# A change to a kernel

A Trainium2 kernel in raw Bass. Each change is traced through the code before it is run; then its result is given, and at the end why.

## The inputs

From the reference program:

~~~python
kernel_name = 'mk_seq_postln_d1_jaxref_r2_db3043'
_drawn_inputs = setup_inputs
def setup_inputs(seed: int=0):
    np.random.seed(seed)
    _w = jnp.asarray
    def _L0_attn_setup():
        import jax, jax.numpy as jnp
        import numpy as np
        import math
        D_MODEL = 512
        NHEAD = 16
        M = 128
        D_K = D_MODEL // NHEAD
        EPS = 1e-06
        def create_orf(key, d_k, m):
            k1, k2 = jax.random.split(key)
            n_blocks = math.ceil(m / d_k)
            blocks = jax.random.normal(k1, (n_blocks, d_k, d_k), dtype=jnp.float32)
            q, _ = jnp.linalg.qr(blocks)
            scale = jnp.linalg.norm(jax.random.normal(k2, (m, d_k), dtype=jnp.float32), axis=1)
            return scale[:, None] * q.reshape(-1, d_k)[:m]
        def feature_map(x, orf):
            m, d_k = orf.shape
            proj = x @ orf.T / d_k ** 0.25
            norm = jnp.sum(x * x, axis=-1, keepdims=True) / (2.0 * math.sqrt(d_k))
            return (jnp.exp(proj - norm) + EPS) / math.sqrt(m)
        key = jax.random.key(seed)
        ks = jax.random.split(key, 10)
        s = 1.0 / math.sqrt(D_MODEL)
        inp = {'x': jax.random.normal(ks[0], (4, 2048, D_MODEL), dtype=jnp.float32)}
        names = ['q', 'k', 'v', 'o']
        for i, n in enumerate(names):
            inp[f'W{n}'] = jax.random.uniform(ks[1 + 2 * i], (D_MODEL, D_MODEL), dtype=jnp.float32, minval=-s, maxval=s)
            inp[f'b{n}'] = jax.random.uniform(ks[2 + 2 * i], (D_MODEL,), dtype=jnp.float32, minval=-s, maxval=s)
        inp['orf'] = create_orf(ks[9], D_K, M)
        return inp
    _L0_attn_in = _L0_attn_setup()
    def _L0_ffn_setup():
        import jax, jax.numpy as jnp
        import numpy as np
        EPS = 1e-05
        @jax.custom_vjp
        def ste_quantize(w):
            scale = jnp.maximum(jnp.mean(jnp.abs(w)), EPS)
            return jnp.clip(jnp.round(w / scale), -1.0, 1.0)
        def _ste_fwd(w):
            return (ste_quantize(w), None)
        def _ste_bwd(_, g):
            return (g,)
        ste_quantize.defvjp(_ste_fwd, _ste_bwd)
        key = jax.random.key(seed)
        k1, k2 = jax.random.split(key)
        x = jax.random.normal(k1, (8, 4096, 512), dtype=jnp.float32)
        weight = jax.random.normal(k2, (512, 512), dtype=jnp.float32) * 0.02
        return {'x': x, 'weight': weight}
    _L0_ffn_in = _L0_ffn_setup()
    _d = {'L0_attn_x': _L0_attn_in['x'], 'L0_attn_Wq': _L0_attn_in['Wq'], 'L0_attn_bq': _L0_attn_in['bq'], 'L0_attn_Wk': _L0_attn_in['Wk'], 'L0_attn_bk': _L0_attn_in['bk'], 'L0_attn_Wv': _L0_attn_in['Wv'], 'L0_attn_bv': _L0_attn_in['bv'], 'L0_attn_Wo': _L0_attn_in['Wo'], 'L0_attn_bo': _L0_attn_in['bo'], 'L0_attn_orf': _L0_attn_in['orf'], 'L0_ffn_weight': _L0_ffn_in['weight']}
    _x0 = _d['L0_attn_x']
    _d['L0_attn_x'] = jax.random.normal(jax.random.fold_in(jax.random.key(seed), 1), (8, 1024, 512), dtype=_x0.dtype)
    del _x0
    return _d
def setup_inputs(seed=0):
    import zlib
    import numpy as np
    out = dict(_drawn_inputs(seed))
    spreads = {}
    factors = {}
    for name, (base, spread) in spreads.items():
        noise = np.random.default_rng([zlib.crc32(name.encode()), seed]).standard_normal(out[name].shape)
        drawn = base * np.exp(spread * noise) if base else spread * noise
        out[name] = jnp.asarray(drawn.astype(out[name].dtype))
    for name, factor in factors.items():
        out[name] = (out[name] * factor).astype(out[name].dtype)
    return out
~~~

## The kernel

This version passes the check below. Parts that the changes do not touch are left out, as marked.

~~~python
import math
from contextlib import ExitStack
import concourse.bass as bass
from concourse import mybir
F32, F32R = mybir.dt.float32, mybir.dt.float32r
ACT, ALU = mybir.ActivationFunctionType, mybir.AluOpType
B, L, D, H, DH, M = 8, 1024, 512, 16, 32, 128
P = 128
KT = D // P
TT = L // P
HG = 4
NG = H // HG
NU = 2 * NG
HALF = L // 2
EPS, LN_EPS, W_EPS = 1e-6, 1e-5, 1e-5
C_EXP = DH ** -0.25
A_SQ = math.sqrt(1.0 / (2.0 * math.sqrt(DH)) / C_EXP)
NR = 2 * HG
QK = 3 * DH + NR
KK = 2 * DH + NR
def is_key(u):
    return u % 2 == 0
def unit_stages(b, u):
    g = u // 2
    def later(k):
        n = NU * b + u + k
        return (n // NU, n % NU) if n < NU * B else None
    def project(unit, h, part):
        return [("P", *unit, h, part)] if unit else []
    def take(kind, unit, h):
        return [(kind, *unit, h)] if unit else []
    def f(*tiles):
        return [("F", b, u, n) for n in tiles]
    def xt(*tiles):
        return [("XT", b + 1, t) for t in tiles] if b + 1 < B else []
    two, three = later(2), later(3)
    p = [project(two, 0, 1), project(two, 1, 0), project(two, 1, 1), project(three, 0, 0)]
    s0, s1, l0, l1 = (take(kind, two, h) for kind in "SL" for h in range(2))
    lift = [("LIFT", *two)] if two else []
    if is_key(u):
        st = [[("ST", b - 1, t)] if u == 0 and b else [] for t in (TT - 2, TT - 1)]
        seq = f(0, 1) + st[0] + p[0] + p[1] + s0 + [("G", b, g, 0), ("G", b, g, 1)] + f(2, 3) + st[1] + l0
        seq += p[2] + [("G", b, g, 2), ("G", b, g, 3)] + f(4, 5) + p[3] + s1 + [("G", b, g, 4), ("G", b, g, 5)]
        seq += f(6, 7) + l1 + lift
        if u == 0 and b == 0:
            seq += [("WF", b)]
        if u == 2 and b + 1 < B:
            seq += [("LX", b + 1, t) for t in range(4)]
        return seq
    norm = [("N", *later(1))] if later(1) else []
    kv = [("G", b, g, 6), ("G", b, g, 7)] + norm
    if u < NU - 1:
        seq = f(0, 1) + p[0]
        if u == NU - 3:
            seq += xt(0) + kv + f(2, 3) + [("KVT", b, g)] + p[1] + s0 + l0 + xt(1, 2, 3)
            seq += [("LX", b + 1, t) for t in range(4, TT) if b + 1 < B]
        else:
            seq += kv + f(2, 3) + [("KVT", b, g)] + p[1] + s0 + l0
        seq += [("GG", b, g, 0), ("R", b, g, 0)] + f(4, 5) + p[2] + f(6, 7) + p[3]
        seq += xt(4) + s1 + l1 + xt(5, 6, 7) if u == NU - 3 else s1 + l1
        seq += [("GG", b, g, 1), ("N", *two)] + lift
        if u == NU - 3:
            seq += [("LR", b, t) for t in range(4)]
        return seq + [("R", b, g, 1)]
    v0 = [("V", b + 1, 0)] if two else []
    seq = f(0, 1) + p[0] + kv + f(2, 3) + [("KVT", b, g)] + p[1] + s0 + l0 + [("GG", b, g, 0), ("R", b, g, 0, 0)]
    seq += f(4, 5) + p[2] + f(6, 7) + s1 + l1 + [("A", b, 0), ("A", b, 1)] + v0 + [("R", b, g, 0, 1), ("GG", b, g, 1)]
    return seq + [("LR", b, t) for t in range(4, TT)]
def output_stages(b):
    more = b + 1 < B
    def v(t):
        return [("V", b + 1, t)] if more else []
    seq = [("O", b, 0), ("LN", b, 0), ("A", b, 2), ("R", b, NG - 1, 1, 0), ("O", b, 1), ("LN", b, 1), ("Y", b, 0), ("A", b, 3)]
    seq += [("O", b, 2), ("YT", b, 0), ("LN", b, 2), ("Y", b, 1)] + v(1) + [("R", b, NG - 1, 1, 1), ("FF", b, 0), ("YT", b, 1)]
    for t in range(3, TT):
        seq += ([("A", b, t + 1)] if t + 1 < TT else []) + [("O", b, t), ("LN", b, t), ("Y", b, t - 1), ("ST", b, t - 3)]
        seq += [("FF", b, t - 2)] + v(t - 1) + [("YT", b, t - 1)]
        if t == 4 and more:
            seq += [("N", b + 1, 1)]
    seq += [("Y", b, TT - 1)] + v(TT - 1) + [("FF", b, TT - 2), ("ST", b, TT - 3), ("YT", b, TT - 1)]
    if more:
        return seq + [("P", b + 1, 2, 0, 0), ("FF", b, TT - 1), ("LIFT", b + 1, 1), ("NL", b + 1)]
    return seq + [("FF", b, TT - 1), ("ST", b, TT - 2), ("ST", b, TT - 1)]
def projected(u, h):
    return [("P", 0, u, h, 0), ("P", 0, u, h, 1), ("S", 0, u, h), ("L", 0, u, h)]
def first(kind, *tiles):
    return [(kind, 0, t) for t in tiles]
PROLOGUE = first("W", 0) + first("LW", 1) + first("XT", 0, 1, 2, 3) + first("V", 0) + first("W", 1) + first("LW", 2)
PROLOGUE += first("XT", 4) + first("V", 1) + first("XT", 5, 6, 7) + first("V", 2) + [("C", 0, 0)] + first("V", 3) + [("C", 0, 1)]
PROLOGUE += projected(0, 0) + projected(0, 1) + [("LIFT", 0, 0)] + first("W", 2) + first("V", 4) + [("N", 0, 0)]
PROLOGUE += projected(1, 0) + first("V", 5) + projected(1, 1) + [("LIFT", 0, 1), ("N", 0, 1), ("NL", 0)] + first("V", 6)
PROLOGUE += [("BO", 0)] + first("W", 3) + first("LW", 3) + first("V", 7) + [("P", 0, 2, 0, 0), ("WA", 0)]
SCHEDULE = list(PROLOGUE)
for _b in range(B):
    for _u in range(NU):
        SCHEDULE += unit_stages(_b, _u)
    SCHEDULE += output_stages(_b)
RING = {"V": "pj", "P": "pj", "O": "pj", "FF": "pj", "F": "ft", "YT": "ft", "N": "nb"}
RING_SIZE = {"pj": 2, "ft": 2, "nb": 1}
def bank_uses(seq):
    at = {stage: n for n, stage in enumerate(seq)}
    last = {ring: [(-1, None)] * size for ring, size in RING_SIZE.items()}
    held, out = {}, []
    for n, stage in enumerate(seq):
# ... lines 105 to 121 left out
def attention_kernel(nc, x, xt, wq, wk, wv, wo, wff, bias, bo, orf, out):
# ... lines 123 to 126 left out
    with ctx:
        def sb(name, shape, dt=F32):
            return ctx.enter_context(nc.sbuf_tensor(name, shape, dt))
        def sem(name):
            return ctx.enter_context(nc.semaphore(name))
        WH = {w: sb(f"W{w}_hi", [P, KT, D], F32R) for w in "qkvo"}
        WL = {w: sb(f"W{w}_lo", [P, KT, D], F32R) for w in "qkvo"}
        WT3 = sb("W_ternary", [P, KT, D], F32R)
        XH, XL = sb("x_hi", [P, KT, L], F32R), sb("x_lo", [P, KT, L], F32R)
        VA = sb("values_then_attention", [P, TT, D])
        ST = sb("stacks", [P, 2, 4 * L], F32R)
        EH, EL = sb("unit_hi", [P, 2, L], F32R), sb("unit_lo", [P, 2, L], F32R)
        SQ = sb("squares", [P, L])
        FE = sb("features", [P, 4, HG, M + 1])
        XR = sb("rows", [P, 4, D])
        BO = sb("out_bias", [P, D])
        ident = sb("ident", [P, P])
        WQS = sb("orf_query", [P, HG, M], F32R)
        MA = sb("orf_key_a", [P, 2 * M], F32R)
        MB = sb("orf_key_b", [P, 2, 2 * M], F32R)
        NP_ = sb("norm_columns", [P, DH])
        ones = sb("ones", [P, P])
        KVS = sb("kv_ksum", [P, 2, 2 * P])
        KVT = sb("kv_ksum_t", [P, 2 * P])
        NH, NN = sb("norm_hi", [P, 2 * P], F32R), sb("norm_rows", [P, 2 * P], F32R)
        DR = sb("den", [P, 2, HALF])
        cols = sb("cols", [P, 128])
        def col(a, n=1):
            return cols[:, a:a + n]
        BC, ABC, BVC = col(0, NU), col(NU, NU), col(2 * NU, KT)
        NEGM, EPSL, EXPO, EV = col(20), col(21), col(22), col(23)
        WSUM, SC, HS, NHS = col(24), col(25), col(26), col(27)
        RSUM, CC = col(28, 2 * NG), col(36, 2 * NG)
        stats = sb("stats", [P, 2, 4, 12])
        def ln(kind, t, a, n=1):
            return stats[:, kind, t % 4, a:a + n]
        PS = [ctx.enter_context(nc.psum_tensor(f"ps{i}", [P, 512], F32)) for i in range(8)]
        BANKS = {"pj": PS[0:2], "ft": PS[2:4], "nb": PS[4:5]}
        ND, DN = PS[5:7], PS[7]
        class Signal:
            def __init__(self, name, per, credit=0, step=1):
                self.sem, self.per, self.credit, self.step = sem(name), per, credit, step
            def nth(self, batch, k):
                return (self.credit + k + batch * self.per) * self.step
# ... lines 171 to 189 left out
        KEY_LIFTS, QUERY_LIFTS = 10, 12
# ... lines 191 to 193 left out
        def unit_lifted(eng, b, u):
            sig, count = lifted[u % 2], (KEY_LIFTS if is_key(u) else QUERY_LIFTS) * (u // 2 + 1)
            eng.wait_ge(sig.sem, sig.nth(b, count))
        def norms_lifted(eng, b, u):
            if u < 0:
                if b:
                    eng.wait_ge(n_lifted[1].sem, n_lifted[1].nth(b, 0))
            elif u == 0:
                eng.wait_ge(n_first.sem, n_first.nth(b, 4))
            else:
                eng.wait_ge(n_lifted[u % 2].sem, n_lifted[u % 2].nth(b, 4 * ((u + 1) // 2)))
        def lift_norms(queue, wait, sig, b, u):
            slot = ST[:, u % 2, :].bitcast(F32)
            wait(v_n.sem, v_n.nth(b, 2 * u + 2))
            for c in range(4):
                src = NN[DH * c:DH * c + NR, :].bitcast(F32).unsqueeze(1)
                if is_key(u):
                    dst = slot[2 * DH:2 * DH + NR, 2 * L:4 * L].rearrange("p (a t) -> p a t", a=2)
                    n = 2
                else:
                    dst = slot[3 * DH:3 * DH + NR, :].rearrange("p (a t) -> p a t", a=HG)
                    n = HG
                queue.dma_start(dst[:, :, 256 * c:256 * (c + 1)], src.broadcast_to([NR, n, 256])).then_inc(sig.sem, 16)
        s_ld, s_k, s_act, s_pool = (sem(n) for n in ("setup_loaded", "setup_consts", "setup_w_hi", "setup_ones"))
        s_wlo, s_chain, s_cols, s_orf = (sem(n) for n in ("setup_w_lo", "setup_chain", "setup_columns", "setup_orf"))
        s_bvo, s_bo, s_abs, s_sum, s_tern = (sem(n) for n in (
            "setup_bias_product", "setup_bias", "setup_w_abs", "setup_w_sum", "setup_ternary"))
        s_pin = sem("carries_a_wait")
        s_wv = [sem(f"setup_wv{k}") for k in range(KT)]
        s_w = [sem(f"setup_w_{w}") for w in "kqof"]
        staged_a = FE[:].rearrange("p a h m -> p (a h m)")[:, 0:KT * D].rearrange("p (k o) -> p k o", k=KT)
        raw = {"v": staged_a, "k": XR[:, :, :], "q": staged_a, "o": XR[:, :, :]}
        raw_ff = XR[:, :, :]
        orf_t = DR[:, 1, 0:P]
        bv_rep = DR[:, 0, :]
        lo_rows = KVT[:, 0:4 * HG]
        masks = KVS[:, 0:2, :].rearrange("p a (b m) -> p (a b) m", m=M)
        def x_stage(b, t):
            flat = XR[:, t % 4, :] if b else VA[:, t, :]
            return flat.rearrange("p (k c) -> p k c", k=KT)
        def x_rows(t):
            return XR[:, t, :].rearrange("p (a m) -> p a m", a=HG) if t < 4 else FE[:, t - 4, :, 0:M]
# ... lines 236 to 250 left out
        BANKING = bank_uses(SCHEDULE)
        def steps():
            for stage, (bank, old) in zip(SCHEDULE, BANKING):
                ps = None if bank is None else BANKS[RING.get(stage[0], "pj")][bank]
                yield stage[0], stage[1], stage[2:], ps, old
        block = ctx.enter_context(nc.Block())
        @block.sync
        def _(sp):
            def by_chunk(w):
                return w.rearrange("p (k o) -> p k o", k=KT)
            def load_x(b, t):
                sp.dma_start(x_stage(b, t), xt_tiles[b, t]).then_inc(d_xl[t].sem, 16)
# ... lines 263 to 269 left out
            for sig in lifted:
                sp.sem_inc(sig.sem, sig.credit * sig.step)
            def wait(semaphore, value):
                sp.wait_ge(semaphore, value)
                sp.sem_inc(s_pin, 1)
            def load_rows(b, t):
                sp.dma_start(x_rows(t), x_tiles[b, t].rearrange("p (a m) -> p a m", a=HG)).then_inc(d_xr[t].sem, 16)
            for kind, b, at, _, _ in steps():
                if kind == "LW":
                    n = at[0]
                    if n < 3:
                        wait(s_wlo, 4 * n)
                    else:
                        wait(s_wlo, 16)
                        wait(s_bvo, 1)
                    dst, src = ((raw["q"], wq), (raw["o"], wo), (raw_ff, wff))[n - 1]
                    sp.dma_start(dst, by_chunk(src)).then_inc(s_w[n], 16)
                elif kind == "LX":
                    t = at[0]
                    if t < 4:
                        wait(d_st[t].sem, d_st[t].nth(b - 1, 0))
                        if b == 1:
                            wait(s_tern, 1)
                    else:
                        wait(v_xlo.sem, v_xlo.nth(b, t - 3))
                    load_x(b, t)
                elif kind == "LR":
                    t = at[0]
                    if t >= 4:
                        wait(t_gg.sem, t_gg.nth(b, 2 * NG))
                    elif b + 1 < B:
                        wait(v_xlo.sem, v_xlo.nth(b + 1, t + 5))
                    else:
                        wait(d_st[t].sem, d_st[t].nth(b, 0))
                    load_rows(b, t)
                elif kind == "LIFT":
                    u = at[0]
                    slot = ST[:, u % 2, :].bitcast(F32)
                    hi, lo, sig = EH[:, u % 2, :].bitcast(F32), EL[:, u % 2, :].bitcast(F32), lifted[u % 2]
                    wait(t_f.sem, t_f.nth(b, 8 * (u - 1)))
                    if u == 1:
                        wait(t_ff.sem, t_ff.nth(b, 0))
                    wait(a_p.sem, a_p.nth(b, 4 * u + 3))
                    for h in range(HG):
                        src = hi[DH * h:DH * (h + 1), :]
# ... lines 315 to 320 left out
                    if is_key(u):
                        for p in range(2):
                            sp.dma_start(slot[0:2 * DH, L * (2 + p):L * (3 + p)],
                                         hi[2 * DH * p:2 * DH * (p + 1), :]).then_inc(sig.sem, 16)
                    wait(v_plo.sem, v_plo.nth(b, 2 * u + 2))
                    for h in range(HG):
                        r, c = (2 * DH * (h % 2) + DH, L * (h // 2)) if is_key(u) else (DH, L * h)
                        sp.dma_start(slot[r:r + DH, c:c + L], lo[DH * h:DH * (h + 1), :]).then_inc(sig.sem, 16)
                elif kind == "N" and at[0] == 0:
                    lift_norms(sp, wait, n_first, b, 0)
        @block.gpsimd
        def _(pool):
            filled = [1]
            def fill_where(t, base, pattern, cm, fill):
                pool.wait_ge(s_k, filled[0])
                filled[0] += 1
                nc.gpsimd.affine_select(out=t, in_=t, compare_op=ALU.not_equal, fill=fill, base=base,
                                        pattern=pattern, channel_multiplier=cm).then_inc(s_k, 1)
# ... lines 339 to 364 left out
            def layer_scale(k, b, t):
                pool.wait_ge(v_ln[k].sem, v_ln[k].nth(b, 5 * t + 5))
                nc.gpsimd.tensor_tensor(ln(k, t, 10), ln(k, t, 8), EXPO, ALU.pow).then_inc(g_ln[k].sem, 1)
                pool.wait_ge(g_ln[k].sem, g_ln[k].nth(b, 2 * t + 1))
                nc.gpsimd.tensor_tensor(ln(k, t, 11), ln(k, t, 9), ln(k, t, 10), ALU.mult).then_inc(g_ln[k].sem, 1)
            def wait(semaphore, value):
                pool.wait_ge(semaphore, value)
                pool.sem_inc(s_pin, 1)
            for kind, b, at, _, _ in steps():
                t = at[0] if at else 0
                if kind == "N" and t > 1:
                    lift_norms(pool, wait, n_lifted[t % 2], b, t)
                elif kind == "NL":
                    wait(t_ff.sem, t_ff.nth(b, 0))
                    lift_norms(pool, wait, n_lifted[1], b, 1)
                elif kind == "A":
                    pool.wait_ge(d_xr[t].sem, d_xr[t].nth(b, 1))
                    if b == 0 and t == 0:
                        pool.wait_ge(s_bo, 1)
                    nc.gpsimd.tensor_tensor(x_rows(t), x_rows(t), BO[:, :].rearrange("p (a m) -> p a m", a=HG), ALU.add).then_inc(g_xb.sem, 1)
                elif kind == "LN":
                    layer_scale(0, b, t)
# ... lines 387 to 389 left out
        def _(act):
# ... lines 391 to 394 left out
            act.dma_start(BC, bias[:, 0:NU]).then_inc(s_ld, 16)
            act.dma_start(BVC, bias[:, NU:NU + KT]).then_inc(s_ld, 16)
            act.dma_start(orf_t, orf).then_inc(s_ld, 16)
            act.dma_start(BO[:, :], bo.unsqueeze(0).broadcast_to([P, D])).then_inc(s_ld, 16)
            def split_hi(b, t):
                act.wait_ge(v_a.sem, v_a.nth(b, 6 + t // 4) + t % 4 // 2 + 1)
                if t < 2:
                    act.wait_ge(t_f.sem, t_f.nth(b, 8 * NU))
                else:
                    act.wait_ge(t_o.sem, t_o.nth(b, t - 1))
                nc.scalar.activation(ST[:, 1, D * (t % 2):D * (t % 2 + 1)], VA[:, t, :], ACT.Copy).then_inc(a_ahi.sem, 1)
            def apply_norm(k, b, t):
                act.wait_ge(g_ln[k].sem, g_ln[k].nth(b, 2 * t + 2))
                row = XR[:, t % 4, :]
                nc.scalar.activation(row, row, ACT.Identity, scale=ln(k, t, 10), bias=ln(k, t, 11))\
                    .then_inc((a_y, a_out)[k].sem, 1)
            for kind, b, at, ps, _ in steps():
                u = at[0] if at else 0
                if kind == "W":
                    if u:
                        act.wait_ge(s_w[u - 1], 16)
                    for k in range(KT):
                        if u == 0:
                            act.wait_ge(s_wv[k], 16)
                        w = "vkqo"[u]
                        nc.scalar.activation(WH[w][:, k, :], raw[w][:, k, :], ACT.Copy).then_inc(s_act, 1)
                elif kind == "WA":
                    act.wait_ge(s_w[3], 16)
                    nc.scalar.activation(WT3[:].rearrange("p k o -> p (k o)"), raw_ff.rearrange("p k o -> p (k o)"), ACT.Abs,
                                         accum_out=WSUM).then_inc(s_abs, 1)
                elif kind == "XT":
                    act.wait_ge(d_xl[u].sem, d_xl[u].nth(b, 1))
                    if b:
                        act.wait_ge(t_p.sem, t_p.nth(b - 1, 2 * NU - 1 + u // 4))
                    nc.scalar.activation(XH[:, :, P * u:P * (u + 1)], x_stage(b, u), ACT.Copy).then_inc(a_xhi.sem, 1)
                elif kind == "V":
                    act.wait_ge(t_v.sem, t_v.nth(b, u + 1))
                    act.wait_ge(v_alo.sem, v_alo.nth(b, u + 1 - TT))
                    nc.scalar.activation(VA[:, u, :], ps[:, :], ACT.Copy).then_inc(a_v.sem, 1)
                elif kind == "S":
# ... lines 435 to 445 left out
                elif kind == "F":
# ... lines 447 to 453 left out
                    elif is_key(v):
                        act.wait_ge(t_g.sem, t_g.nth(b, 4 * v + r + 1))
                        act.wait_ge(v_ks.sem, v_ks.nth(b, 7 * (v // 2) + max(r, 1)))
                    else:
                        act.wait_ge(t_gg.sem, t_gg.nth(b, v - 1 + r // 4 + 1))
                    nc.scalar.activation(FE[:, n % 4, :, 0:M], ps[:, :].rearrange("p (a m) -> p a m", a=HG),
                                         ACT.Exp, scale=C_EXP).then_inc(a_exp.sem, 1)
                elif kind == "G" and at[1] == 7:
                    kv = ND[0]
                    act.wait_ge(t_g.sem, t_g.nth(b, 8 * u + 8))
                    nc.scalar.activation(EV, kv[:, M:M + 1], ACT.Copy, scale=EPS).then_inc(a_kc.sem, 1)
                    act.wait_ge(t_kvt.sem, t_kvt.nth(b, u))
                    act.wait_ge(a_kc.sem, a_kc.nth(b, 3 * u + 1))
                    if b == 0 and u == 0:
                        act.wait_ge(s_cols, 1)
                    nc.scalar.activation(KVT[:, 0:M], kv[:, 0:M], ACT.Identity, bias=EV,
                                         accum_out=RSUM[:, 2 * u:2 * u + 1]).then_inc(a_kc.sem, 1)
                    nc.scalar.activation(KVT[:, M:2 * M], kv[:, 2 * M:3 * M], ACT.Identity, bias=EPSL,
                                         accum_out=RSUM[:, 2 * u + 1:2 * u + 2]).then_inc(a_kc.sem, 1)
                elif kind == "GG":
                    g, h = u, at[1]
# ... lines 475 to 478 left out
                    nc.scalar.activation(DR[:, h, :], DN[:, :], ACT.Identity,
                                         bias=CC[:, 2 * g + 1:2 * g + 2]).then_inc(a_den.sem, 1)
                elif kind == "A":
                    split_hi(b, u)
# ... lines 483 to 494 left out
        def _(dve):
            for sig in (v_a, v_alo, v_ylo, v_ln[0], v_ln[1]):
                dve.sem_inc(sig.sem, sig.credit * sig.step)
            chain = [0]
            def link(ins):
                chain[0] += 1
                ins.then_inc(s_chain, 1)
                dve.wait_ge(s_chain, chain[0])
            def constant_columns():
                dve.wait_ge(s_k, 8)
                nc.vector.reduce_sum(NEGM, lo_rows, axis=mybir.AxisListType.X)
                dve.wait_ge(s_ld, 16 * 4)
                nc.vector.tensor_scalar(ABC, BC, A_SQ, None, ALU.mult)
                for k in range(KT):
                    last = nc.vector.tensor_scalar(bv_rep[:, P * k:P * (k + 1)], ones[:, :], BVC[:, k:k + 1], None, ALU.mult)
                last.then_inc(s_cols, 1)
            def constant_rows():
# ... lines 512 to 519 left out
                for h in range(HG):
                    r = slice(2 * DH, 3 * DH)
                    nc.vector.tensor_tensor(WQS[r, h, :], wT[r, 0:M], rounded[r, :].bitcast(F32), ALU.subtract)
                for p in range(2):
                    for a in range(2):
                        r = slice(DH * a, DH * (a + 1))
                        nc.vector.tensor_tensor(MB[r, p, M * a:M * (a + 1)], wT[r, 0:M], rounded[r, :].bitcast(F32), ALU.subtract)
                nc.vector.tensor_copy(WQS[3 * DH:QK, :, :], masks[3 * DH:QK])
                last = nc.vector.tensor_copy(MB[2 * DH:KK, :, :].rearrange("p a (b m) -> p (a b) m", b=2), masks[2 * DH:KK])
                last.then_inc(s_orf, 1)
            def ternary():
                dve.wait_ge(s_sum, 1)
                link(nc.vector.tensor_scalar(SC, ND[1][:, 0:1], 1.0 / (D * D), W_EPS, ALU.mult, ALU.max))
                link(nc.vector.tensor_scalar(HS, SC, 0.5, None, ALU.mult))
                link(nc.vector.tensor_scalar(NHS, SC, -0.5, None, ALU.mult))
                below = DR[:, 1, :]
                for k in range(KT):
                    link(nc.vector.tensor_scalar(below, raw_ff[:, k, :], NHS, None, ALU.is_lt))
                    ins = nc.vector.scalar_tensor_tensor(out=WT3[:, k, :], in0=raw_ff[:, k, :], scalar=HS, in1=below,
                                                         op0=ALU.is_gt, op1=ALU.subtract)
                    if k + 1 < KT:
                        link(ins)
                ins.then_inc(s_tern, 1)
            def layer_stats(k, b, t, source):
                sig, row, n = v_ln[k], XR[:, t % 4, :], 5 * t
                source().then_inc(sig.sem, 1)
                dve.wait_ge(sig.sem, sig.nth(b, n + 1))
                nc.vector.bn_stats(ln(k, t, 0, 6), row).then_inc(sig.sem, 1)
                dve.wait_ge(sig.sem, sig.nth(b, n + 2))
                dve.sem_inc(s_pin, 1)
                nc.vector.bn_aggr(ln(k, t, 6, 2), ln(k, t, 0, 6)).then_inc(sig.sem, 1)
                dve.wait_ge(sig.sem, sig.nth(b, n + 3))
                nc.vector.tensor_scalar(ln(k, t, 8), ln(k, t, 7), LN_EPS, None, ALU.add).then_inc(sig.sem, 1)
                nc.vector.tensor_scalar(ln(k, t, 9), ln(k, t, 6), -1.0, None, ALU.mult).then_inc(sig.sem, 1)
            def add_features(b, g, r):
                if r == 0:
                    return
                dve.wait_ge(a_exp.sem, a_exp.nth(b, 16 * g + r + 1))
                total = DR[:, 0, :].rearrange("p (a m) -> p a m", a=HG)
                if r == 1:
                    dve.wait_ge(v_a.sem, v_a.nth(b, max(2 * g - 1, 0)))
                    ins = nc.vector.tensor_tensor(total, FE[:, 0, :, 0:M], FE[:, 1, :, 0:M], ALU.add)
                else:
                    dve.wait_ge(v_ks.sem, v_ks.nth(b, 7 * g + r - 1))
                    ins = nc.vector.tensor_tensor(total, total, FE[:, r % 4, :, 0:M], ALU.add)
                ins.then_inc(v_ks.sem, 1)
            def split_lo(b, t):
                dve.wait_ge(a_ahi.sem, a_ahi.nth(b, t + 1))
                nc.vector.tensor_tensor(ST[:, 1, 1024 + D * (t % 2):1024 + D * (t % 2 + 1)], VA[:, t, :],
                                        ST[:, 1, D * (t % 2):D * (t % 2 + 1)].bitcast(F32), ALU.subtract).then_inc(v_alo.sem, 1)
            for kind, b, at, ps, _ in steps():
                u = at[0] if at else 0
                if kind == "W":
                    for k in range(KT):
                        w = "vkqo"[u]
                        dve.wait_ge(s_act, 4 * u + k + 1)
                        nc.vector.tensor_tensor(WL[w][:, k, :], raw[w][:, k, :], WH[w][:, k, :].bitcast(F32),
                                                ALU.subtract).then_inc(s_wlo, 1)
                elif kind == "C":
                    (constant_columns, constant_rows)[u]()
                elif kind == "BO":
                    dve.wait_ge(s_bvo, 1)
                    nc.vector.tensor_tensor(BO[:, :], DN[:, :], BO[:, :], ALU.add).then_inc(s_bo, 1)
                elif kind == "WF":
                    ternary()
                elif kind == "XT":
                    dve.wait_ge(a_xhi.sem, a_xhi.nth(b, u + 1))
                    c = slice(P * u, P * (u + 1))
                    nc.vector.tensor_tensor(XL[:, :, c], x_stage(b, u), XH[:, :, c].bitcast(F32),
                                            ALU.subtract).then_inc(v_xlo.sem, 1)
                elif kind == "L":
                    h, half = at[1], slice(HALF * at[1], HALF * (at[1] + 1))
                    dve.wait_ge(a_p.sem, a_p.nth(b, 2 * (2 * u + h) + 2))
                    if h == 0:
                        unit_lifted(dve, b, u - 2)
                    nc.vector.scalar_tensor_tensor(out=EL[:, u % 2, half], in0=ps[:, :], scalar=BC[:, u:u + 1],
                                                   in1=EH[:, u % 2, half].bitcast(F32), op0=ALU.add,
                                                   op1=ALU.subtract).then_inc(v_plo.sem, 1)
                elif kind == "N":
                    dve.wait_ge(t_n.sem, t_n.nth(b, u + 1))
                    norms_lifted(dve, b, u - 1)
                    nc.vector.tensor_copy(NH[:, :], ps[:, 0:256]).then_inc(v_n.sem, 1)
                    dve.wait_ge(v_n.sem, v_n.nth(b, 2 * u + 1))
                    nc.vector.scalar_tensor_tensor(out=NN[:, :], in0=NH[:, :].bitcast(F32), scalar=NEGM,
                                                   in1=ps[:, 0:256], op0=ALU.mult, op1=ALU.add).then_inc(v_n.sem, 1)
                elif kind == "KVT":
                    dve.wait_ge(t_kvt.sem, t_kvt.nth(b, u + 1))
                    nc.vector.tensor_copy(KVS[:, u % 2, :], DN[:, 0:2 * P]).then_inc(v_kvc.sem, 1)
                elif kind == "F" and is_key(u):
                    add_features(b, u // 2, at[1])
                elif kind == "G" and at[1] == 7:
                    dve.wait_ge(a_kc.sem, a_kc.nth(b, 3 * u + 3))
                    nc.vector.tensor_scalar(CC[:, 2 * u:2 * u + 2], RSUM[:, 2 * u:2 * u + 2], EPS, None,
                                            ALU.mult).then_inc(v_c.sem, 1)
                elif kind == "R":
                    g, h = u, at[1]
# ... lines 616 to 621 left out
                    nc.vector.scalar_tensor_tensor(
                        out=VA[:, 4 * h + t0:4 * h + t1, P * g:P * (g + 1)],
                        in0=ND[h][:, P * t0:P * t1].rearrange("p (t c) -> p t c", c=P),
                        scalar=CC[:, 2 * g:2 * g + 1], in1=den.rearrange("p (t c) -> p t c", c=P),
                        op0=ALU.add, op1=ALU.mult).then_inc(v_a.sem, len(parts))
                elif kind == "A":
                    split_lo(b, u)
# ... lines 629 to 636 left out
                elif kind == "YT":
                    dve.wait_ge(a_yhi.sem, a_yhi.nth(b, u + 1))
                    nc.vector.tensor_tensor(ST[:, 1, 2560:3072], ps[:, :], ST[:, 1, 2048:2560].bitcast(F32),
                                            ALU.subtract).then_inc(v_ylo.sem, 1)
                elif kind == "FF":
                    dve.wait_ge(t_ff.sem, t_ff.nth(b, u + 1))
# ... lines 643 to 646 left out
        def _(pe):
# ... lines 648 to 650 left out
            def products(out, terms):
                for n, (a, b) in enumerate(terms):
                    last = mm(out, a, b, start=(n == 0), stop=(n == len(terms) - 1))
                return last
            for kind, b, at, ps, old in steps():
                u = at[0] if at else 0
                if old is not None:
                    sig, value = old_bank(old)
                    pe.wait_ge(sig.sem, value)
                if kind == "BO":
                    pe.wait_ge(s_cols, 1)
                    pe.wait_ge(s_w[2], 16)
                    for k in range(KT):
                        last = mm(DN[:, :], bv_rep[:, P * k:P * (k + 1)], raw["o"][:, k, :], start=(k == 0), stop=(k == KT - 1))
                    last.then_inc(s_bvo, 1)
                elif kind == "WF":
                    pe.wait_ge(s_abs, 1)
                    mm(ND[1][:, 0:1], ones[:, :], WSUM, start=True, stop=True).then_inc(s_sum, 1)
                elif kind == "V":
                    c = slice(P * u, P * (u + 1))
                    pe.wait_ge(v_xlo.sem, v_xlo.nth(b, u + 1))
                    for k in range(KT):
                        if b == 0 and u == 0:
                            pe.wait_ge(s_wlo, k + 1)
                        mm(ps[:, :], XH[:, k, c], WH["v"][:, k, :], start=(k == 0), stop=False)
                        mm(ps[:, :], XH[:, k, c], WL["v"][:, k, :], start=False, stop=False)
                        last = mm(ps[:, :], XL[:, k, c], WH["v"][:, k, :], start=False, stop=(k == KT - 1))
                    last.then_inc(t_v.sem, 1)
                elif kind == "P":
# ... lines 680 to 699 left out
                elif kind == "F":
                    r = at[1]
                    if r == 0:
                        if b == 0 and u == 0:
                            pe.wait_ge(s_orf, 1)
                        unit_lifted(pe, b, u)
                        norms_lifted(pe, b, u)
# ... lines 707 to 717 left out
                elif kind == "G":
# ... lines 719 to 724 left out
                    if r == 0:
                        pe.wait_ge(v_a.sem, v_a.nth(b, max(2 * u - 1, 0)))
                    for h in range(HG):
                        rows = slice(DH * h, DH * (h + 1))
# ... lines 729 to 737 left out
                elif kind == "KVT":
                    pe.wait_ge(a_kc.sem, a_kc.nth(b, 3 * u + 3))
                    pe.wait_ge(a_den.sem, a_den.nth(b, 2 * u))
                    if b == 0 and u == 0:
                        pe.wait_ge(s_bo, 1)
                    nc.tensor.transpose(DN[:, 0:P], KVT[:, 0:M], ident[:, :])
                    nc.tensor.transpose(DN[:, P:2 * P], KVT[:, M:2 * M], ident[:, :]).then_inc(t_kvt.sem, 1)
                elif kind == "GG":
                    g, half = u, at[1]
                    if half == 0:
                        pe.wait_ge(v_kvc.sem, v_kvc.nth(b, g + 1))
                    else:
                        pe.wait_ge(v_a.sem, v_a.nth(b, 2 * g))
                        if b == 0 and g == 0:
                            pe.wait_ge(s_tern, 1)
                    pe.wait_ge(a_den.sem, a_den.nth(b, 2 * g + half))
                    pe.wait_ge(a_exp.sem, a_exp.nth(b, 16 * g + 8 + 4 * half + 4))
                    for bank, c in ((DN, P), (ND[half], 0)):
                        for h in range(HG):
                            last = mm(bank[DH * h:DH * (h + 1), :], KVS[:, g % 2, c + DH * h:c + DH * (h + 1)],
                                      FE[:, h, :, 0:M], start=True, stop=True, tile_position=(0, DH * h))
                    last.then_inc(t_gg.sem, 1)
                elif kind == "O":
                    pe.wait_ge(v_alo.sem, v_alo.nth(b, u + 1))
                    if b == 0 and u == 0:
                        pe.wait_ge(s_wlo, 16)
                    ah = ST[:, 1, D * (u % 2):D * (u % 2 + 1)]
                    al = ST[:, 1, 1024 + D * (u % 2):1024 + D * (u % 2 + 1)]
                    terms = [t for k in range(KT) for t in (
                        (ah[:, P * k:P * (k + 1)], WH["o"][:, k, :]), (ah[:, P * k:P * (k + 1)], WL["o"][:, k, :]),
                        (al[:, P * k:P * (k + 1)], WH["o"][:, k, :]))]
                    products(ps[:, :], terms).then_inc(t_o.sem, 1)
                elif kind == "YT":
                    pe.wait_ge(a_y.sem, a_y.nth(b, u + 1))
                    for k in range(KT):
                        last = nc.tensor.transpose(ps[:, P * k:P * (k + 1)], XR[:, u % 4, P * k:P * (k + 1)], ident[:, :])
                    last.then_inc(t_yt.sem, 1)
                elif kind == "FF":
                    pe.wait_ge(v_ylo.sem, v_ylo.nth(b, u + 1))
                    terms = [t for k in range(KT) for t in (
                        (ST[:, 1, 2048 + P * k:2048 + P * (k + 1)], WT3[:, k, :]),
                        (ST[:, 1, 2560 + P * k:2560 + P * (k + 1)], WT3[:, k, :]))]
                    products(ps[:, :], terms).then_inc(t_ff.sem, 1)
def kernel(**inputs):
    import numpy as _np
    import concourse.bacc as _bacc
    from concourse import mybir as _mybir
    from concourse.bass_utils import run_bass_kernel_spmd as _run
    def given(name):
        return _np.ascontiguousarray(inputs["L0_" + name])
    def weight(name):
        return _np.ascontiguousarray(given(name).T.reshape(KT, P, D).transpose(1, 0, 2)).reshape(P, KT * D)
    def columns(name):
        return given(name).reshape(KT, P).T
# ... lines 792 to 795 left out
    laid_out = {"x": x, "x_t": xt, "Wq_t": weight("attn_Wq"), "Wk_t": weight("attn_Wk"), "Wv_t": weight("attn_Wv"),
                "Wo_t": weight("attn_Wo"), "ffn_t": weight("ffn_weight"), "bias_columns": bias, "bo": given("attn_bo"),
                "orf_t": _np.tile(given("attn_orf").T, (4, 1))}
    nc = _bacc.Bacc("TRN2", target_bir_lowering=False, num_devices=1)
    arrays, args = {}, []
    for name, a in laid_out.items():
        a = _np.ascontiguousarray(a)
        arrays["in_" + name] = a
        args.append(nc.dram_tensor("in_" + name, a.shape, _mybir.dt.from_np(a.dtype), kind="ExternalInput").ap())
    args.append(nc.dram_tensor("out_0", (B, L, D), _mybir.dt.float32, kind="ExternalOutput").ap())
# ... lines 806 to 809 left out
~~~

## The check

Each version is built for the chip and then run in the instruction-level simulator with its race detector on. The run must end, and the outputs must be finite and agree with the reference within bounds. A version can fail by a data race, a semaphore race, a deadlock, NaN or inf, wrong values, a read of memory that it has not written, or a refusal by the build. The simulator fills memory that was never written with NaN and refuses most reads of bytes that still belong to an earlier tile.

## Change 1, to the kernel above

~~~diff
--- before.py
+++ after.py
@@ -39,18 +39,22 @@
     lift = [("LIFT", *two)] if two else []
     if is_key(u):
         st = [[("ST", b - 1, t)] if u == 0 and b else [] for t in (TT - 2, TT - 1)]
-        seq = f(0, 1) + st[0] + p[0] + p[1] + s0 + [("G", b, g, 0), ("G", b, g, 1)] + f(2, 3) + st[1] + l0
+        seq = f(0, 1) + (p[0] if u else []) + p[1] + s0 + l0 + [("G", b, g, 0), ("G", b, g, 1)] + f(2, 3) + st[0]
         seq += p[2] + [("G", b, g, 2), ("G", b, g, 3)] + f(4, 5) + p[3] + s1 + [("G", b, g, 4), ("G", b, g, 5)]
-        seq += f(6, 7) + l1 + lift
+        seq += f(6, 7) + l1 + lift + st[1]
         if u == 0 and b == 0:
-            seq += [("WF", b)]
+            seq += [("WA", 0, k) for k in range(KT)]
+        if u == 2 and b == 0:
+            seq += [("WF", 0, k) for k in range(KT)]
         if u == 2 and b + 1 < B:
             seq += [("LX", b + 1, t) for t in range(4)]
         return seq
     norm = [("N", *later(1))] if later(1) else []
     kv = [("G", b, g, 6), ("G", b, g, 7)] + norm
     if u < NU - 1:
-        seq = f(0, 1) + p[0]
+        seq = p[0] + f(0, 1)
+        if u == 1 and b == 0:
+            seq += [("WS", 0)]
         if u == NU - 3:
             seq += xt(0) + kv + f(2, 3) + [("KVT", b, g)] + p[1] + s0 + l0 + xt(1, 2, 3)
             seq += [("LX", b + 1, t) for t in range(4, TT) if b + 1 < B]
@@ -63,7 +67,7 @@
             seq += [("LR", b, t) for t in range(4)]
         return seq + [("R", b, g, 1)]
     v0 = [("V", b + 1, 0)] if two else []
-    seq = f(0, 1) + p[0] + kv + f(2, 3) + [("KVT", b, g)] + p[1] + s0 + l0 + [("GG", b, g, 0), ("R", b, g, 0, 0)]
+    seq = p[0] + f(0, 1) + kv + f(2, 3) + [("KVT", b, g)] + p[1] + s0 + l0 + [("GG", b, g, 0), ("R", b, g, 0, 0)]
     seq += f(4, 5) + p[2] + f(6, 7) + s1 + l1 + [("A", b, 0), ("A", b, 1)] + v0 + [("R", b, g, 0, 1), ("GG", b, g, 1)]
     return seq + [("LR", b, t) for t in range(4, TT)]
 def output_stages(b):
@@ -71,25 +75,27 @@
     def v(t):
         return [("V", b + 1, t)] if more else []
     seq = [("O", b, 0), ("LN", b, 0), ("A", b, 2), ("R", b, NG - 1, 1, 0), ("O", b, 1), ("LN", b, 1), ("Y", b, 0), ("A", b, 3)]
-    seq += [("O", b, 2), ("YT", b, 0), ("LN", b, 2), ("Y", b, 1)] + v(1) + [("R", b, NG - 1, 1, 1), ("FF", b, 0), ("YT", b, 1)]
+    seq += [("O", b, 2), ("YT", b, 0), ("LN", b, 2), ("Y", b, 1)] + v(1) + [("FF", b, 0), ("YT", b, 1)]
     for t in range(3, TT):
         seq += ([("A", b, t + 1)] if t + 1 < TT else []) + [("O", b, t), ("LN", b, t), ("Y", b, t - 1), ("ST", b, t - 3)]
         seq += [("FF", b, t - 2)] + v(t - 1) + [("YT", b, t - 1)]
+        if t == 3:
+            seq += [("R", b, NG - 1, 1, 1)]
         if t == 4 and more:
             seq += [("N", b + 1, 1)]
     seq += [("Y", b, TT - 1)] + v(TT - 1) + [("FF", b, TT - 2), ("ST", b, TT - 3), ("YT", b, TT - 1)]
     if more:
-        return seq + [("P", b + 1, 2, 0, 0), ("FF", b, TT - 1), ("LIFT", b + 1, 1), ("NL", b + 1)]
+        return seq + [("P", b + 1, 2, 0, 0), ("P", b + 1, 2, 0, 1), ("FF", b, TT - 1), ("LIFT", b + 1, 1), ("NL", b + 1)]
     return seq + [("FF", b, TT - 1), ("ST", b, TT - 2), ("ST", b, TT - 1)]
 def projected(u, h):
     return [("P", 0, u, h, 0), ("P", 0, u, h, 1), ("S", 0, u, h), ("L", 0, u, h)]
 def first(kind, *tiles):
     return [(kind, 0, t) for t in tiles]
 PROLOGUE = first("W", 0) + first("LW", 1) + first("XT", 0, 1, 2, 3) + first("V", 0) + first("W", 1) + first("LW", 2)
-PROLOGUE += first("XT", 4) + first("V", 1) + first("XT", 5, 6, 7) + first("V", 2) + [("C", 0, 0)] + first("V", 3) + [("C", 0, 1)]
-PROLOGUE += projected(0, 0) + projected(0, 1) + [("LIFT", 0, 0)] + first("W", 2) + first("V", 4) + [("N", 0, 0)]
-PROLOGUE += projected(1, 0) + first("V", 5) + projected(1, 1) + [("LIFT", 0, 1), ("N", 0, 1), ("NL", 0)] + first("V", 6)
-PROLOGUE += [("BO", 0)] + first("W", 3) + first("LW", 3) + first("V", 7) + [("P", 0, 2, 0, 0), ("WA", 0)]
+PROLOGUE += first("XT", 4) + first("V", 1) + first("XT", 5, 6, 7) + first("V", 2) + [("C", 0, 0)] + first("W", 2) + first("V", 3)
+PROLOGUE += projected(0, 0) + projected(0, 1) + [("LIFT", 0, 0), ("C", 0, 1)] + first("V", 4) + [("N", 0, 0)]
+PROLOGUE += projected(1, 0) + first("V", 5) + projected(1, 1) + [("LIFT", 0, 1)] + first("V", 6) + [("N", 0, 1), ("NL", 0)]
+PROLOGUE += [("BO", 0)] + first("W", 3) + first("V", 7) + first("LW", 3) + [("P", 0, 2, 0, 0), ("P", 0, 2, 0, 1)]
 SCHEDULE = list(PROLOGUE)
 for _b in range(B):
     for _u in range(NU):
@@ -155,8 +161,8 @@
             return cols[:, a:a + n]
         BC, ABC, BVC = col(0, NU), col(NU, NU), col(2 * NU, KT)
         NEGM, EPSL, EXPO, EV = col(20), col(21), col(22), col(23)
-        WSUM, SC, HS, NHS = col(24), col(25), col(26), col(27)
-        RSUM, CC = col(28, 2 * NG), col(36, 2 * NG)
+        SC, HS, NHS = col(25), col(26), col(27)
+        RSUM, CC, WSUM = col(28, 2 * NG), col(36, 2 * NG), col(44, KT)
         stats = sb("stats", [P, 2, 4, 12])
         def ln(kind, t, a, n=1):
             return stats[:, kind, t % 4, a:a + n]
@@ -216,8 +222,8 @@
                 queue.dma_start(dst[:, :, 256 * c:256 * (c + 1)], src.broadcast_to([NR, n, 256])).then_inc(sig.sem, 16)
         s_ld, s_k, s_act, s_pool = (sem(n) for n in ("setup_loaded", "setup_consts", "setup_w_hi", "setup_ones"))
         s_wlo, s_chain, s_cols, s_orf = (sem(n) for n in ("setup_w_lo", "setup_chain", "setup_columns", "setup_orf"))
-        s_bvo, s_bo, s_abs, s_sum, s_tern = (sem(n) for n in (
-            "setup_bias_product", "setup_bias", "setup_w_abs", "setup_w_sum", "setup_ternary"))
+        s_bvo, s_bo, s_abs, s_sum, s_scale, s_tern = (sem(n) for n in (
+            "setup_bias_product", "setup_bias", "setup_w_abs", "setup_w_sum", "setup_w_scale", "setup_ternary"))
         s_pin = sem("carries_a_wait")
         s_wv = [sem(f"setup_wv{k}") for k in range(KT)]
         s_w = [sem(f"setup_w_{w}") for w in "kqof"]
@@ -289,7 +295,7 @@
                     if t < 4:
                         wait(d_st[t].sem, d_st[t].nth(b - 1, 0))
                         if b == 1:
-                            wait(s_tern, 1)
+                            wait(s_tern, KT)
                     else:
                         wait(v_xlo.sem, v_xlo.nth(b, t - 3))
                     load_x(b, t)
@@ -420,8 +426,7 @@
                         nc.scalar.activation(WH[w][:, k, :], raw[w][:, k, :], ACT.Copy).then_inc(s_act, 1)
                 elif kind == "WA":
                     act.wait_ge(s_w[3], 16)
-                    nc.scalar.activation(WT3[:].rearrange("p k o -> p (k o)"), raw_ff.rearrange("p k o -> p (k o)"), ACT.Abs,
-                                         accum_out=WSUM).then_inc(s_abs, 1)
+                    nc.scalar.activation(WT3[:, u, :], raw_ff[:, u, :], ACT.Abs, accum_out=WSUM[:, u:u + 1]).then_inc(s_abs, 1)
                 elif kind == "XT":
                     act.wait_ge(d_xl[u].sem, d_xl[u].nth(b, 1))
                     if b:
@@ -527,19 +532,17 @@
                 nc.vector.tensor_copy(WQS[3 * DH:QK, :, :], masks[3 * DH:QK])
                 last = nc.vector.tensor_copy(MB[2 * DH:KK, :, :].rearrange("p a (b m) -> p (a b) m", b=2), masks[2 * DH:KK])
                 last.then_inc(s_orf, 1)
-            def ternary():
+            def weight_scale():
                 dve.wait_ge(s_sum, 1)
-                link(nc.vector.tensor_scalar(SC, ND[1][:, 0:1], 1.0 / (D * D), W_EPS, ALU.mult, ALU.max))
+                link(nc.vector.reduce_sum(SC, ND[1][:, 0:KT], axis=mybir.AxisListType.X))
+                link(nc.vector.tensor_scalar(SC, SC, 1.0 / (D * D), W_EPS, ALU.mult, ALU.max))
                 link(nc.vector.tensor_scalar(HS, SC, 0.5, None, ALU.mult))
-                link(nc.vector.tensor_scalar(NHS, SC, -0.5, None, ALU.mult))
-                below = DR[:, 1, :]
-                for k in range(KT):
-                    link(nc.vector.tensor_scalar(below, raw_ff[:, k, :], NHS, None, ALU.is_lt))
-                    ins = nc.vector.scalar_tensor_tensor(out=WT3[:, k, :], in0=raw_ff[:, k, :], scalar=HS, in1=below,
-                                                         op0=ALU.is_gt, op1=ALU.subtract)
-                    if k + 1 < KT:
-                        link(ins)
-                ins.then_inc(s_tern, 1)
+                nc.vector.tensor_scalar(NHS, SC, -0.5, None, ALU.mult).then_inc(s_scale, 1)
+            def ternary(k):
+                dve.wait_ge(s_scale, 1)
+                link(nc.vector.tensor_scalar(WT3[:, k, :], raw_ff[:, k, :], NHS, None, ALU.is_lt))
+                nc.vector.scalar_tensor_tensor(out=WT3[:, k, :], in0=raw_ff[:, k, :], scalar=HS, in1=WT3[:, k, :].bitcast(F32),
+                                               op0=ALU.is_gt, op1=ALU.subtract).then_inc(s_tern, 1)
             def layer_stats(k, b, t, source):
                 sig, row, n = v_ln[k], XR[:, t % 4, :], 5 * t
                 source().then_inc(sig.sem, 1)
@@ -580,8 +583,10 @@
                 elif kind == "BO":
                     dve.wait_ge(s_bvo, 1)
                     nc.vector.tensor_tensor(BO[:, :], DN[:, :], BO[:, :], ALU.add).then_inc(s_bo, 1)
+                elif kind == "WS":
+                    weight_scale()
                 elif kind == "WF":
-                    ternary()
+                    ternary(u)
                 elif kind == "XT":
                     dve.wait_ge(a_xhi.sem, a_xhi.nth(b, u + 1))
                     c = slice(P * u, P * (u + 1))
@@ -596,6 +601,8 @@
                                                    in1=EH[:, u % 2, half].bitcast(F32), op0=ALU.add,
                                                    op1=ALU.subtract).then_inc(v_plo.sem, 1)
                 elif kind == "N":
+                    if b == 0 and u == 0:
+                        dve.wait_ge(s_orf, 1)
                     dve.wait_ge(t_n.sem, t_n.nth(b, u + 1))
                     norms_lifted(dve, b, u - 1)
                     nc.vector.tensor_copy(NH[:, :], ps[:, 0:256]).then_inc(v_n.sem, 1)
@@ -663,9 +670,9 @@
                     for k in range(KT):
                         last = mm(DN[:, :], bv_rep[:, P * k:P * (k + 1)], raw["o"][:, k, :], start=(k == 0), stop=(k == KT - 1))
                     last.then_inc(s_bvo, 1)
-                elif kind == "WF":
-                    pe.wait_ge(s_abs, 1)
-                    mm(ND[1][:, 0:1], ones[:, :], WSUM, start=True, stop=True).then_inc(s_sum, 1)
+                elif kind == "WS":
+                    pe.wait_ge(s_abs, KT)
+                    mm(ND[1][:, 0:KT], ones[:, :], WSUM, start=True, stop=True).then_inc(s_sum, 1)
                 elif kind == "V":
                     c = slice(P * u, P * (u + 1))
                     pe.wait_ge(v_xlo.sem, v_xlo.nth(b, u + 1))
@@ -749,7 +756,7 @@
                     else:
                         pe.wait_ge(v_a.sem, v_a.nth(b, 2 * g))
                         if b == 0 and g == 0:
-                            pe.wait_ge(s_tern, 1)
+                            pe.wait_ge(s_scale, 1)
                     pe.wait_ge(a_den.sem, a_den.nth(b, 2 * g + half))
                     pe.wait_ge(a_exp.sem, a_exp.nth(b, 16 * g + 8 + 4 * half + 4))
                     for bank, c in ((DN, P), (ND[half], 0)):
@@ -773,6 +780,8 @@
                         last = nc.tensor.transpose(ps[:, P * k:P * (k + 1)], XR[:, u % 4, P * k:P * (k + 1)], ident[:, :])
                     last.then_inc(t_yt.sem, 1)
                 elif kind == "FF":
+                    if b == 0 and u == 0:
+                        pe.wait_ge(s_tern, KT)
                     pe.wait_ge(v_ylo.sem, v_ylo.nth(b, u + 1))
                     terms = [t for k in range(KT) for t in (
                         (ST[:, 1, 2048 + P * k:2048 + P * (k + 1)], WT3[:, k, :]),
~~~

### Trace

1. The diff, hunk by hunk.
 - Key units: `p[0]` dropped at u=0, L(two,0) before G 0,1, stores ST(b-1,6) and ST(b-1,7) later, `WA` split into four at b=0 u=0, `WF` split into four at b=0 u=2.
 - Query units: `p[0]` before `f(0, 1)`; `WS` at b=0 u=1. Same swap at u=7.
 - `output_stages`: R(b,3,1,1) moved behind YT(b,2); P(b+1,2,0,1) added.
 - Prologue: W 2 earlier, C 1 after projected(0,*), N 1 and NL after V 6, LW 3 after V 7, WA gone, P(0,2,0,1) added.
 - Columns: `WSUM` is col(44, 4). New semaphore `s_scale`.
 - SP: LX waits `s_tern` for 4. ACT: WA per k into `WT3[:, u, :]`. DVE: `weight_scale`, `ternary(k)`, an `s_orf` wait in N 0. PE: WS matmul to `ND[1][:, 0:KT]`, GG waits `s_scale`, FF waits `s_tern` 4.

2. Projection multiset. Unit u issues P(u+2,0,1), P(u+2,1,0), P(u+2,1,1), P(u+3,0,0). At u=0, P(2,0,1) is now dropped; the prologue issues it for b=0 and `output_stages` for b+1. At u=6, `p[0]` is P(b+1,0,0,1), kept since u is nonzero. Unit 7 omits `p[3]`, P(b+1,2,0,0), which the output stages issue. Each piece appears once, and pairs (u,h) still finish in order, so XT's `t_p.nth(b - 1, 2 * NU - 1 + u // 4)` still means P(7,0) and P(7,1). At u=5, P(7,0,1) precedes XT 0; P(b+1,0,0,0) comes after XT 0..3.

3. Do the two pj banks jam? The prologue ends V7, P(2,0,0), P(2,0,1); P(2,1,0) needs V7's bank, which ACT's V7 copy frees. In the output stages P(b+1,2,0,*) sits in one bank and FF 7 in the other; P(2,1,0) needs FF 7's consumer, which runs on DVE before any unit-0 work there. `bank_uses` and `old_bank` are partly left out, but they compute from SCHEDULE. P(3,0,0) needs the bank that L(2,0) frees, and L now comes earlier. No cycle.

4. L(two,0) earlier on DVE. It waits `a_p` from ACT's S, placed just before, and `unit_lifted(dve, b, u)`. LIFT(u) is issued two units back, and PE has already needed it for F(u,0). `add_features` for r=2,3 now follows L; PE's G 0,1 come after S and P in the list and nothing L needs sits behind G. Closed.

5. ACT exp at u=1: n=0 reuses the FE slot of key tile 4, requiring `t_g` 5; G 4,5 are in u=0. `v_ks` comes from DVE's u=0 F stages. So F(1,0), F(1,1) can drain, and PE reaches WS.

6. WA. LW 3 waits `s_wlo` 16 and `s_bvo` 1, so the XR bytes of raw o are dead. ACT waits `s_w[3]` 16 and writes `WT3[:, k, :]` and WSUM column 44+k, four increments of `s_abs`. Columns: RSUM 28..35, CC 36..43, WSUM 44..47, inside 128. No overlap. `SC` stays at 25.

7. WS. PE waits `s_abs` 4, then ones^T times WSUM gives [128,4] in PS[6]. Operands are fp32 SBUF, output fp32 PSUM, legal. Each column is the cross-partition total of one k. Could this clear another group's bits in ND[1]? The first R reading ND[1] belongs to GG half 1, and GG(0,0,1) waits `s_scale` 1. G accumulates in ND[0], as ACT reads `kv = ND[0]`. The old WF wrote ND[1] between G 5 and G 6 as well. So no open group is there.

8. `weight_scale`. `s_sum` orders PE's write before DVE's PSUM read. reduce_sum over 4 columns into SC, linked; SC times 1/D², max W_EPS, linked; HS linked; NHS increments `s_scale`. The Trainium skill (VectorE page) warns that DRAIN does not make a same-engine read-after-write safe; each dependent read here has a semaphore wait. The value equals mean absolute weight, as before.

9. `ternary(k)`. It waits `s_scale`, writes is_lt (0 or 1) into WT3[:,k,:], waits by `link`, then in place (raw > HS) minus WT3. Output and in1 are the same addresses element by element, so no shifted overlap arises. ACT's Abs writes are ordered before through `s_abs`, `s_sum`. Is the result right? w>HS gives 1, w<NHS gives -1, otherwise 0. Four increments; FF at (0,0) waits 4, and SP's LX(1,0) waits 4.

10. Do raw_ff bytes in XR survive until u=2? At b=0 no ST precedes, LR is at u=5, and LX(1,t<4) follows WF in the list and waits `s_tern` 4. SP's LIFT(4) stands before LX, so DVE reaches WF without needing SP past that point.

11. Old GG wait on `s_tern` also guarded DR[:,1], used as `below` and as `orf_t`. `below` now lives in WT3. `orf_t` is read in `constant_rows`, before `weight_scale` on DVE and finished under `s_orf`, which DVE waits in N 0. PE's `s_scale` wait then precedes ACT's DR write for half 1. Closed.

12. C 1 moved behind projected(0,*) and LIFT 0. `constant_rows` is partly left out. Printed: it reads `wT`, `rounded`, `masks` (KVS), writes WQS and MB, increments `s_orf`. PE's first F waits `s_orf`; KVS is next written at KVT. The new `s_orf` wait before N 0's NH write covers a scratch shared with the norm tiles. Does any step before C 1 need `s_orf`? DVE's L(0,0) waits ACT's S, whose lines are left out; S needs ABC, made in C 0 under `s_cols`. Whether S waits anything more is not printed, nor is the place of `wT`. Nothing printed closes a cycle.

13. W 2 earlier: ACT waits `s_w[1]`, DVE waits `s_act` 8+k+1; W order stays 0,1,2,3, so the counts hold. LW 2 waits `s_wlo` 8, independent of it. N 1 after V 6: PE's single nb bank frees after DVE's N 0, and NL waits `v_n` 4. S(2,0), the next writer of SQ, is still later.

14. R(b,3,1,1), tiles 6 and 7. It increments `v_a` by 1. With step 2 (consistent with whole R adding two parts), A(4), A(5) need 14+1=15, supplied by R(3,1,0). A(6), A(7) need 16; A(6) is issued in the t=5 trip, R at the end of t=3. ACT's V(b+1,6) waits `v_alo` for tile 6. ND[1] and DR of the next batch wait `v_a.nth(b+1, 0)`, the full count. Does DVE wait before R for something that needs R? O(3), Y, YT(2) and FF(1) touch tiles up to 3 and A(4). No cycle.

15. ST moves. ST(b-1,6), ST(b-1,7) use XR 2 and 3 and their stats slots. The next XR writer is LX(b+1,t<4) at the end of u=2, waiting `d_st[t].nth(b, 0)`, all stores of batch b-1; ST 7 is issued at the end of u=0. For b=7, LR at u=5 waits `d_st` too. No engine's unit-0 stage needs the stores.

16. Weighing. Every changed count (`s_tern` 4, `s_abs` 4, `s_scale` 1) matches its increments. The riskiest new access is the in-place use of WT3 for Abs, the compare and the final value; `link` and `s_scale` order it, and FF's `pe.wait_ge(s_tern, KT)` closes it. The remaining doubt is C 1's move across lines not printed. The forecast is a pass.

Verdict before the run: it passes the check (chance of passing: 82 in 100).

### Result

The version passed the check. It also gave the right result on a Trainium2 chip.

## Why change 1 passed

A near version failed with a data race:

~~~text
RaceCondition: Single-core race (core 0)
WRITE(norm_hi) without proper synchronization with prior op READ(norm_hi) which is DVE instruction #45, but this WRITE is only synchronized with DVE instructions through #41.
Prior Instruction I-6571 : DVE TensorTensor out=[dt.float32r@orf_query_set+33152:[[512, 32], [1, 128]]] in=[dt.float32@den_set+66048:[[1024, 32], [1, 128]], dt.float32@norm_hi_set+16384:[[256, 32], [1, 128]]] op=AluOpType.subtract 
Current Instruction I-6579 : DVE TensorCopy wait:S[n_done]>=2 out=[dt.float32r@norm_hi_set:[[256, 128], [1, 256]]] in=[dt.float32@ps4_set:[[512, 128], [1, 256]]]  update:S[norms_ready]++1
~~~

From that version to this one:

~~~diff
--- before.py
+++ after.py
@@ -602,4 +602,6 @@
                                                    op1=ALU.subtract).then_inc(v_plo.sem, 1)
                 elif kind == "N":
+                    if b == 0 and u == 0:
+                        dve.wait_ge(s_orf, 1)
                     dve.wait_ge(t_n.sem, t_n.nth(b, u + 1))
                     norms_lifted(dve, b, u - 1)
~~~

The tightest place is `("C", 0, 1)`, moved from before `projected(0, 0)` to just after `("LIFT", 0, 0)`. `constant_rows` reads `rounded`. Its definition is not printed, but the message shows the `WQS` subtract (I-6571) reading `norm_hi`, which is `NH`. N 0 then writes `NH` with `nc.vector.tensor_copy(NH[:, :], ps[:, 0:256])`, which is I-6579.

The near version lacks only `dve.wait_ge(s_orf, 1)` under `b == 0 and u == 0`. Its copy carried only the wait `n_done` >= 2, and by the message it was synchronized with DVE work only through #41; which wait gave that cover is not shown. The read was #45.

Here `last.then_inc(s_orf, 1)` sits on the final copy of `constant_rows`, after that read, so the wait closes the write-after-read. The rule comes from the message: DVE program order alone does not count as synchronization. The Trainium skill (VectorE page) measures only same-engine read-after-write as stale; for this write-after-read a chip run of the near version is not run.

In the earlier passing kernel C 1 stood before `L(0,0)`. The likely protection was indirect: PE's V 4 waited for a pj bank that an L freed, and `t_n` followed V 4, so the N 0 wait covered C 1. `old_bank` is partly left out.

The version with the wait passed the check, and its chip run was right.

The trace in hindsight. Step 12 decided it: it named "The new `s_orf` wait before N 0's NH write" and its purpose. That `rounded` lies in `NH` was a guess there, since the defining line is left out; the message confirms it. Step 16 called the in-place use of WT3 the riskiest new access and kept C 1's move as the remaining doubt; the near version broke at NH, on C 1's move. Steps 3, 5, 12, 13 and 14 lean on left-out lines (bank waits, F waits, S, the SQ writer, the `v_a` step). The pass settles step 12's doubt about a cycle through S, and the pj-bank question of step 3, for the simulator; the chip run was also right.

To carry over. When a setup stage that uses another stage's tile as scratch is moved past the work whose semaphores indirectly covered it, check that the tile's next writer waits, directly or through another engine, on an increment carried by the last scratch read or a later compute instruction of its engine, or that an explicit drain stands between the two, even on the same Vector queue.
